# A change to a kernel

A Trainium2 kernel in raw Bass. Each change is traced through the code before it is run; then its result is given, and at the end why.

## The inputs

From the reference program:

~~~python
kernel_name = 'mk_conv_preact_d2_conv_nchw512_361ed1'
~~~

The reference program's inputs, by name, type and shape:

~~~text
x: float32 [8, 512, 32, 32]
L0_conv_Wqkv: float32 [512, 1536]
L0_conv_bqkv: float32 [1536]
L0_conv_Wout: float32 [512, 512]
L0_conv_bout: float32 [512]
L1_conv_ln_w: float32 [512]
L1_conv_ln_b: float32 [512]
L1_conv_wq: float32 [8, 64, 64]
L1_conv_wk: float32 [8, 64, 64]
L1_conv_wv: float32 [8, 64, 64]
L1_conv_w_out: float32 [512, 512]
L1_conv_b_out: float32 [512]
L1_conv_off_dw_w: float32 [64, 1, 6, 6]
L1_conv_off_dw_b: float32 [64]
L1_conv_off_pw_w: float32 [2, 64]
L1_conv_cpb_w1: float32 [128, 2]
L1_conv_cpb_b1: float32 [128]
L1_conv_cpb_w2: float32 [128, 128]
L1_conv_cpb_b2: float32 [128]
L1_conv_cpb_w3: float32 [1, 128]
L1_conv_cpb_b3: float32 [1]
~~~

## The kernel

This version passes the check below. Parts that the changes do not touch are left out, as marked.

~~~python
from contextlib import ExitStack
import concourse.bass as bass
from concourse import mybir
ALU = mybir.AluOpType
ACT = mybir.ActivationFunctionType
F32 = mybir.dt.float32
F32R = mybir.dt.float32r
BF16 = mybir.dt.bfloat16
AX = mybir.AxisListType
P = 128
B, C, HW = 8, 512, 1024
CT = C // P
HEADS, D = 8, 64
PAIRS = HEADS // 2
KT = HW // P
# ... lines 16 to 24 left out
STEPS = PAIRS * KT
OUTS = STEPS // 2
# ... lines 27 to 62 left out
def build(nc, x, wqkv, bqk, bv, wo0, bo0, lnw, lnb, lnwt, lnbt, wqT, wkT, wvT, woT, bo1, dww, dwb, pwT,
          w1T, b1, w2T, b2, w3c, b3, c_ident, c_gavg, c_gxy, c_grid, out):
    with ExitStack() as ctx:
        def sb(name, shape, dt=F32):
            return ctx.enter_context(nc.sbuf_tensor(name, shape, dt))
        def sem(name):
            return ctx.enter_context(nc.semaphore(name))
# ... lines 70 to 91 left out
        IDENT = sb("ident", [P, P])
# ... lines 93 to 96 left out
        AT_QK = SBUF_END - 32768
# ... lines 98 to 107 left out
        X = at("x_image", [P, CT, HW], AT_QK)
# ... lines 109 to 165 left out
        RC = sb("recips", [P, 2, 4])
        RB = sb("recips_b", [P, 2, 256])
# ... lines 168 to 172 left out
        WT = sb("pixel_weights_T", [P, PXT, CT, 32])
        KV = sb("sampled", [P, CT, 64])
        KZR = sb("k_blocks", [P, CT * WIN * 8 + 16])
        KZ = KZR[:, 0:CT * WIN * 8].rearrange("p (t u e) -> p t u e", t=CT, u=WIN)
        VZ = sb("v_blocks", [P, CT, P])
        FP = sb("log_parts", [64, 3, P], BF16)
        FR = sb("log_rest", [64, P])
        SM = sb("sim", [P, PXT * CT, 8])
        SMX = sb("sim_max", [P, 64])
        SMS = sb("sim_sum", [P, 64])
        PS = ctx.enter_context(nc.psum_tensor("banks", [P, 8, 512], F32))
        BIG = PS[:, 0:4].rearrange("p (r s) n -> p r (s n)", r=2)
        TB = PS[:, 4:6]
        TB_ALL = TB.rearrange("p s n -> p (s n)")
        OB = PS[:, 6]
        MB = PS[:, 7]
        GSO = OB[:, 256:264]
        GSM = MB[:, 0:8]
        OM_ALL = PS[:, 6:8].rearrange("p s n -> p (s n)")
        rows_dram = nc.dram_tensor("mlp_rows", [ROWS, PTS, WIN * C], BF16).ap()
        w1_dram = nc.dram_tensor("mlp_w1_dram", [3, ROWS, P], BF16).ap()
        rc_dram = nc.dram_tensor("recips_dram", [2, 4, P], F32).ap()
        wqk_dram = nc.dram_tensor("wqk_split", [PAIRS, 2, P, 2, CT, P], F32).ap()
        wo_dram = nc.dram_tensor("wo_split_dram", [2, P, 2, CT, C], F32).ap()
        wv_dram = nc.dram_tensor("wv_split", [P, 2, CT, C], F32).ap()
        x2_dram = nc.dram_tensor("x2_dram", [B, P, CT, HW], F32).ap()
        zeroed = sem("zeroed")
        w_in = sem("w_in")
        w1_out = sem("w1_out")
        w1_in = sem("w1_in")
        w1_split = sem("w1_split")
        w_ready = sem("w_ready")
        full = [sem("ring_full0"), sem("ring_full1")]
        free = [sem("ring_free0"), sem("ring_free1")]
        x_in = sem("x_in")
# ... lines 208 to 220 left out
        gn_sum = sem("gn_sum")
        gn_var = sem("gn_var")
        gn_rstd = sem("gn_rstd")
# ... lines 224 to 239 left out
        qk_split_hi = sem("qk_split_hi")
        qk_split = sem("qk_split")
        split_out = sem("split_out")
        wv_in = sem("wv_in")
        wq_in = [sem("wq_in0"), sem("wq_in1")]
        q_hi = sem("q_hi")
        k_hi = sem("k_hi")
        mx = sem("mx")
        t_full = sem("turned_full")
        t_free = [sem("turned_free0"), sem("turned_free1")]
        piece_full = sem("piece_full")
        piece_hi = sem("piece_hi")
        piece_free = sem("piece_free")
# ... lines 253 to 258 stand in the diff
        wo1_in = sem("wo1_in")
        xr_in = [sem("xr_in0"), sem("xr_in1"), sem("xr_in2"), sem("xr_in3")]
        x2_out = sem("x2_out")
        gn2_ready = sem("gn2_ready")
        gnorm_dve = sem("gnorm_dve")
        gnorm_act = sem("gnorm_act")
        ln_var = sem("ln_var")
        ln_rstd = sem("ln_rstd")
        ln_ready = sem("ln_ready")
        xp_done = sem("xp_done")
        xp_mul = sem("xp_mul")
        xp_affine = sem("xp_affine")
        conv_done = sem("conv_done")
# ... lines 272 to 284 left out
        vz_done = sem("vz_done")
# ... lines 286 to 310 left out
        dve_step = sem("dve_step")
# ... lines 312 to 314 left out
        def wait_full(eng, name):
            eng.wait_ge(full[USE[name] % 2], USE[name] // 2 + 1)
# ... lines 317 to 325 left out
        def wait_after(eng, s, count):
            if count > 0:
                eng.wait_ge(s, count)
# ... lines 329 to 342 left out
        def h2_bank(c):
            return (TB[:, 0], TB[:, 1], MB)[c % 3]
        block = ctx.enter_context(nc.Block())
        @block.sync
        def _(sp):
            loads = [(BQK[:], bqk), (BO0[:], bo0), (BO1[:], bo1),
# ... lines 349 to 351 left out
                     (IDENT[:], c_ident), (GXY[:], c_gxy), (GRID[:], c_grid)]
# ... lines 353 to 355 left out
            for t in range(CT):
                sp.dma_start(X[:, t], x[0].rearrange("(t p) n -> p t n", p=P)[:, t]).then_inc(x0_in[t], 16)
# ... lines 358 to 390 left out
                sp.dma_start(W1R[32 * s:32 * s + 3 * ROWS], w1_dram.rearrange("i b m -> (i b) m")).then_inc(w1_in, 16)
            sp.wait_ge(split_out, 48)
            def load_wq(c, i):
                g = 2 * PAIRS * i + c
                if c < 2 and i:
                    sp.wait_ge(piece_full, (i - 1) * MAXES + (10 if c == 0 else 12))
                elif c in (2, 3) and i:
                    wait_full(sp, ("q" if c == 2 else "k", 0, i))
                elif c >= 4:
                    sp.wait_ge(piece_full, i * MAXES + (c - 4) * 2 + 2)
                sp.dma_start(WQ[:, g % 2].bitcast(F32), wqk_dram[c // 2, c % 2]).then_inc(wq_in[g % 2], 16)
            load_wq(2, 0)
            load_wq(3, 0)
# ... lines 404 to 414 stand in the diff
                                 rc_dram[b, 2 * h:2 * h + 2].rearrange("m q -> (m q)").partition_broadcast(D))\
                        .then_inc(rb_in[b], 16)
            def rows_to_dram(j):
                sp.wait_ge(e_done, 6 * (j + 1))
                if j:
                    rows_landed(sp, j)
                for s in range(PTS):
                    sp.dma_start(rows_dram[0:6, s].rearrange("b (o n) -> o b n", n=C), E[s:64:PTS]).then_inc(rows_out, 16)
            def load_rows(part, j):
                sp.wait_ge(rows_out, (j + 1) * 16 * PTS)
                cols = (slice(0, FIRST_ROWS), slice(FIRST_ROWS, WIN * C))[part]
                for s in range(4):
                    for d in range(3):
# ... lines 428 to 430 left out
                sp.wait_ge(x2_out, 64 * (j + 1))
                for t in range(CT):
                    sp.dma_start(XR[:, t], x2_dram[j, :, t]).then_inc(xr_in[t], 16)
            def load_wo1(j):
                sp.wait_ge(l3_done, j * WIN + WIN)
                sp.wait_ge(wo_out, 32)
                sp.dma_start(WO1[:].bitcast(F32), wo_dram[1]).then_inc(wo1_in, 16)
            def store(j):
                yj = out[j].rearrange("(t p) n -> p t n", p=P)
                for t in range(CT):
                    if t < 2:
                        wait_emptied(sp, ("o1", t, j))
                    else:
# ... lines 444 to 450 stand in the diff
                    if u in (2, 6) and not i:
                        sp.wait_ge(wo_lo, 1 if u == 2 else 2)
                        sp.dma_start(wo_dram[0 if u == 2 else 1], WOS[:].bitcast(F32)).then_inc(wo_out, 16)
                    if u == 2 and not i:
                        sp.dma_start(WOR[:], woT.rearrange("(t p) n -> p t n", p=P)).then_inc(wo_raw, 16)
                    if u in (1, 3, 5, 7):
                        load_wq(4 + u // 2, i)
# ... lines 458 to 466 stand in the diff
                sp.wait_ge(av_full, i * OUTS + OUTS - 1)
                sp.wait_ge(wo_out, 16)
                sp.dma_start(WO0[:].bitcast(F32), wo_dram[0]).then_inc(wo0_in, 16)
                sp.wait_ge(av_full, i * OUTS + OUTS)
                for t in range(CT):
                    sp.dma_start(XR[:, t], x[i].rearrange("(t p) n -> p t n", p=P)[:, t]).then_inc(xr_in[t], 16)
                for t in range(CT):
                    if t == CT - 1 and i:
                        wait_full(sp, ("o0", t, i))
                        load_rows(0, i - 1)
                    wait_emptied(sp, ("o0", t, i))
                    sp.dma_start(x2_dram[i, :, t], X2[:, t]).then_inc(x2_out, 16)
                if i:
# ... lines 480 to 496 left out
        def _(pool):
# ... lines 498 to 506 left out
            rstd(GRS[:], GVE[:], CT, gn_var, gn_rstd, 1)
            for i in range(B):
                if i + 1 < B:
                    rstd(GRS[:], GVE[:], CT, gn_var, gn_rstd, 2 * i + 2)
                rstd(GRS[:], GVE[:], CT, gn_var, gn_rstd, min(2 * i + 3, 2 * B))
# ... lines 512 to 527 left out
        def _(pe):
            def project(name, weights, n0, hi, lo, dst=None, needs=None):
# ... lines 530 to 532 left out
                for k in range(CT):
                    for n in range(2):
                        if needs:
                            needs(n, k, name[2])
                        for a, half in ((0, hi), (1, hi), (0, lo)):
                            mm = pe.matmul(dst[:, 512 * n:512 * n + 512], weights[:, a, k, n0:n0 + P],
                                           half[:, k, 512 * n:512 * n + 512], start=(k == 0 and a == 0 and half is hi),
                                           stop=(k == CT - 1 and half is lo))
# ... lines 541 to 543 left out
            def project_halves(dst, weights, c, ks):
                for k in ks:
                    for a, half in ((0, XH), (0, XL), (1, XH)):
                        mm = pe.matmul(dst, weights[:, a, k], half[:, k, c:c + 512], start=(k == 0 and a == 0 and half is XH),
# ... lines 548 to 560 left out
            def scores(n, i):
# ... lines 562 to 569 left out
                for c in range(2):
                    for a, b in ((0, 2), (0, 3), (1, 2)):
                        for h in range(2):
                            rows = slice(D * h, D * h + D)
# ... lines 574 to 579 left out
            def turn(n, h, i):
                wait_emptied(pe, ("s", 2 * n + h, i))
                if h:
                    pe.wait_ge(t_free[0], i * STEPS + n + 1)
                else:
                    wait_after(pe, t_free[1], i * STEPS + n)
                    if n == 0 and i >= 2:
                        pe.wait_ge(o1d_done, i - 1)
                for kt in range(KT):
                    mm = pe.transpose(TB[:, kt // 4, kt % 4 * P:kt % 4 * P + P],
                                      PB[:, 2 * h + n % 2, kt * P:(kt + 1) * P], IDENT[:])
                mm.then_inc(t_full, 1)
            def value_product(u, half, i):
                p = u // 4
                if half == 0:
                    pe.wait_ge(t_free[0], i * STEPS + 2 * u + 2)
                    pe.wait_ge(t_free[1], i * STEPS + 2 * u + 2)
                    wait_after(pe, ot_done, i * OUTS + u)
                    if u == 0 and i:
                        pe.wait_ge(off_done, i)
                for kt in range(4 * half, 4 * half + 4):
                    for h in range(2):
                        hc = (2 * p + h) * D
                        mm = pe.matmul(OB[D * h:D * h + D, 0:256], V[:, kt, hc:hc + D], PT[:, u % 2, h, kt],
# ... lines 604 to 609 stand in the diff
                pe.wait_ge(wq_in[w], 16 * (PAIRS * i + p))
                wait_after(pe, piece_free, (i * 3 + p - 1) * PIECES + which)
                if n == 0 and i >= 2:
                    pe.wait_ge(o1c_done, i - 1)
                project_halves(MB, WQ[:, w], c, range(CT)).then_inc(piece_full, 1)
            def group_sums(k, dst, after=0):
                pe.wait_ge(gn_in, k)
                wait_after(pe, vz_done, after)
                pe.matmul(dst, GAVG[:], GST[:].rearrange("p t s -> p (t s)"), start=True, stop=True,
                          skip_group_check=True).then_inc(gn_sum, 1)
            def values(n, i):
                if n == 0:
                    pe.wait_ge(xl_done, i * CT + CT)
# ... lines 623 to 625 left out
                for s in range(2):
                    tt = 2 * n + s
                    for k in range(CT):
                        for half, a in ((XH, 0), (XH, 1), (XL, 0)):
                            mm = pe.matmul(slot(("v", n, i))[:, 512 * s:512 * s + 512], half[:, k, P * tt:P * tt + P],
                                           WV[:, a, k], start=(k == 0 and half is XH and a == 0),
                                           stop=(k == CT - 1 and half is XL))
                filled(mm, ("v", n, i))
            def offsets(j):
# ... lines 635 to 637 left out
                for t in range(CT):
                    mm = pe.matmul(OB[0:64, 4 * t:4 * t + 4], TG[:, t], PWZ[:], start=(t == 0), stop=True,
                                   skip_group_check=True)
                mm.then_inc(off_full, 1)
            def turn_weights(j):
# ... lines 643 to 645 left out
                for t in range(CT):
                    mm = pe.transpose(MB[:, P * t:P * t + P], PW[:, P * t:P * t + P], IDENT[:])
                mm.then_inc(pw_turned, 1)
            def sample(f, j):
# ... lines 650 to 652 left out
                for r in range(4):
                    for t in range(CT):
                        mm = pe.matmul(MB[32 * t:32 * t + 32, P * r:P * r + P], WT[:, 4 * f + r, t],
                                       XP[:, 4 * f + r, P * t:P * t + P], start=(r == 0), stop=True,
                                       skip_group_check=True)
                mm.then_inc(kvt_full, 1)
            def turn_rows():
                for r in range(4):
                    mm = pe.transpose(MB[:, P * r:P * r + P], PW[:, P * r:P * r + P], IDENT[:])
                return mm
            def turn_sampled(f, j):
                pe.wait_ge(kvt_done, 2 * j + f + 1)
                turn_rows().then_inc(kv_full, 1)
            def sampled_keys(j):
                pe.wait_ge(kv_done, 2 * j + 2)
                for t in range(CT):
                    mm = pe.matmul(MB[:, 64 * t:64 * t + 64], WKB[:, t], KV[:, t],
                                   start=(t == 0), stop=True, skip_group_check=True)
                mm.then_inc(kp_full, 1)
            def similarities(f, j):
                pe.wait_ge(kz_done, j + 1)
                wait_after(pe, sim_done, 2 * j + f)
                for r in range(4):
                    for t in range(CT):
                        c0 = (t * WIN + 2 * (4 * f + r)) * 8
                        mm = pe.matmul(MB[32 * t:32 * t + 32, P * r:P * r + P], KZR[:, c0:c0 + 32],
                                       A[:, t, P * (4 * f + r):P * (4 * f + r) + P], start=(r == 0), stop=True,
                                       skip_group_check=True)
                mm.then_inc(simt_full, 1)
            def turn_similarities(f, j):
                pe.wait_ge(simt_done, 2 * j + f + 1)
                turn_rows().then_inc(sim_full, 1)
            def sampled_values(j):
                pe.wait_ge(sim_done, 2 * j + 2)
                for t in range(CT):
                    mm = pe.matmul(MB[0:64, P * t:P * t + P], KV[:, t], WVB[:, t],
                                   start=(t == 0), stop=True, skip_group_check=True)
                mm.then_inc(vp_full, 1)
            def pixels(n, i):
                pe.wait_ge(gnorm_dve, 4 * i + n + 1)
                pe.wait_ge(gnorm_act, 4 * i + n + 1)
                if i:
                    if n < 2:
                        pe.wait_ge(gn_var, min(2 * i + 3, 2 * B))
# ... lines 697 to 700 left out
                for s in range(2):
                    for t in range(CT):
                        mm = pe.transpose(dst[:, 512 * s + P * t:512 * s + P * (t + 1)],
                                          A[:, t, P * (2 * n + s):P * (2 * n + s + 1)], IDENT[:])
# ... lines 705 to 708 left out
            def channel(t, i):
                pe.wait_ge(xp_done, i + 1)
                wait_free(pe, ("tc", t, i))
                for r in range(PXT):
                    mm = pe.transpose(slot(("tc", t, i))[:, P * r:P * (r + 1)], XP[:, r, P * t:P * (t + 1)], IDENT[:])
# ... lines 714 to 722 left out
            def mlp(j, i):
# ... lines 724 to 747 left out
                def mlp3(v):
                    for w in range(2):
                        pe.wait_ge(h2_done[w], j * UNITS + 2 * v + 2)
                    for s in range(4):
                        mm = pe.matmul(OB[32 * s:32 * s + 32, :], W3Z[:, 31 - v:63 - v],
                                       H2[:, (2 * v + s // 2) % 4, 512 * (s % 2):512 * (s % 2) + 512],
                                       start=(v == 0), stop=(v == WIN - 1), skip_group_check=True)
# ... lines 755 to 783 left out
            def turn_bias(j):
# ... lines 785 to 787 left out
                for t in range(CT):
                    mm = pe.transpose(TB[:, 0, P * t:P * t + P], BSR[:, P * t:P * t + P], IDENT[:])
                mm.then_inc(bt_full, 1)
            def attend(j):
                pe.wait_ge(az_done, j * 2 + 2)
                for t in range(CT):
# ... lines 794 to 796 left out
                    for r in range(PXT):
                        c0 = (r * CT + t) * P
                        mm = pe.transpose(dst[:, P * r:P * r + P], AZ[:, c0:c0 + P], IDENT[:])
# ... lines 800 to 837 left out
            group_sums(1, GSM)
            pe.wait_ge(v_split_hi, 2)
            pe.wait_ge(v_split, 2)
            for n in range(4):
                values(n, 0)
            first_pair(0, 0)
            first_pair(1, 0)
            pe.wait_ge(w_in, 16 * N_LOADS)
            pe.wait_ge(w_ready, 1)
            pe.wait_ge(w1_in, 64)
            scores(0, 0)
            for i in range(B):
                for n in range(STEPS):
                    if n + 1 < STEPS:
                        scores(n + 1, i)
# ... lines 853 to 861 stand in the diff
                        values(0, i + 1)
                    if i and n == 25:
                        turn_sampled(0, i - 1)
                    if i and n == 26:
                        turn_sampled(1, i - 1)
                    if i and n == 28:
                        turn_similarities(0, i - 1)
                    if i and n == 29:
                        turn_similarities(1, i - 1)
                    turn(n, 1, i)
                    if i and n == 1:
                        offsets(i - 1)
                    if i and n == 23:
                        turn_weights(i - 1)
                    if i and n == 24:
                        sample(0, i - 1)
                    if i and n == 25:
# ... lines 879 to 892 stand in the diff
                    values(1, i + 1)
                pe.wait_ge(wo0_in, 16 * (i + 1))
                for t in range(CT):
                    project(("o0", t, i), WO0, P * t, OTH, OTL, needs=attended if t == 0 else None)
                if i + 1 < B:
                    values(2, i + 1)
                group_sums(min(2 * i + 3, 2 * B), GSM, i)
                if i + 1 < B:
                    values(3, i + 1)
                if i:
                    mlp(i - 1, i)
                else:
                    for n in range(4):
# ... lines 906 to 937 left out
            pe.wait_ge(vz_done, B)
# ... lines 939 to 945 left out
        def _(act):
# ... lines 947 to 950 left out
            def high_piece(n, i):
# ... lines 952 to 954 left out
                act.activation(QK[:, p % 2, 2 * (which // 2), c:c + 512], MB, ACT.Identity,
# ... lines 956 to 965 left out
            def copy_turned(n, i):
                act.wait_ge(t_full, i * TILES + 2 * n + 1)
                if n % 2 == 0 and n >= 4:
                    act.wait_ge(av_full, i * OUTS + n // 2 - 1)
# ... lines 970 to 972 left out
                act.activation(PT[:, n // 2 % 2, 0, :, P * j:P * j + P],
                               TB.rearrange("p s (k q) -> p (s k) q", k=4), ACT.Copy).then_inc(t_free[0], 1)
# ... lines 975 to 978 left out
            def tanh(j):
                act.wait_ge(off_full, j + 1)
                act.activation(OFF[:], OB[0:64, 0:16], ACT.Tanh).then_inc(off_done, 1)
            def keep_sampled(f, j):
                act.wait_ge(kvt_full, 2 * j + f + 1)
                act.activation(PW[:], MB, ACT.Copy).then_inc(kvt_done, 1)
            def keep_similarities(f, j):
                act.wait_ge(simt_full, 2 * j + f + 1)
                act.activation(PW[:], MB, ACT.Copy).then_inc(simt_done, 1)
# ... lines 988 to 997 left out
            def mlp(j, i):
# ... lines 999 to 1003 left out
                for n in range(2):
                    relu1(n)
                    if i is not None:
                        act.wait_ge(tpx_full[0], 2 * (i - 1) + n + 1)
                        act.activation(XP[:, 4 * n:4 * n + 2].rearrange("p b c -> p (b c)"), TB_ALL,
                                       ACT.Copy).then_inc(tpx_done[0], 1)
# ... lines 1010 to 1021 left out
            def bias_rows(j):
                act.wait_ge(l3_done, j * WIN + WIN)
                act.activation(BSR, OB, ACT.Identity, bias=B3[:, 0:1]).then_inc(bsr_done, 1)
# ... lines 1025 to 1028 left out
            def query(t, i):
                wait_full(act, ("lq", t, i))
                freed(act.activation(A[:, t], slot(("lq", t, i)), ACT.Copy), ("lq", t, i))
            def attend(j):
                wait_full(act, ("at", 0, j))
                for a in range(4):
                    ins = act.activation(raster(AT[:, 0])[:, a], windowed(slot(("at", 0, j)))[:, a], ACT.Copy)
                freed(ins, ("at", 0, j))
                act.wait_ge(atm_full, j + 1)
                for a in range(4):
                    ins = act.activation(raster(AT[:, 2])[:, a], windowed(OM_ALL)[:, a], ACT.Copy)
                ins.then_inc(atm_done, 1)
            def apply_values(j):
                for t in range(CT):
                    if t in (0, 3):
                        wait_full(act, ("av", t, j))
                        src = slot(("av", t, j))
                    else:
                        act.wait_ge(avb_full if t == 1 else avm_full, j + 1)
                        src = TB_ALL if t == 1 else OM_ALL
                    act.activation(OLH[:, t], src, ACT.Copy).then_inc(al_hi, 1)
            def wo_high(k):
                act.wait_ge(wo_raw, 16 * (k + 1))
# ... lines 1052 to 1057 stand in the diff
                    act.wait_ge(xl_done, (i + 2) * CT)
                act.activation(OTH[:, t], OT[:, t], ACT.Copy).then_inc(ot_hi, 1)
            def x_high(t, i):
                act.wait_ge(xn, i * CT + t + 1)
                act.activation(XH[:, t], X[:, t], ACT.Copy).then_inc(xh_done, 1)
            act.wait_ge(wv_raw, 16)
            for t in range(2):
                act.activation(WV[:, 0, 2 * t:2 * t + 2], W[:, 2 * t:2 * t + 2, 2 * C:3 * C], ACT.Copy)\
                    .then_inc(v_split_hi, 1)
            for t in range(CT):
                x_high(t, 0)
            act.wait_ge(q_scaled, 1)
            for t in range(CT):
                for w, dst in enumerate((WQS, WKS)):
                    act.activation(dst[:, :, 0, t], W[:, t, C * w:C * w + C].rearrange("p (c m) -> p c m", m=P),
                                   ACT.Copy).then_inc(qk_split_hi, 1)
            act.wait_ge(w_in, 16 * N_LOADS)
            act.wait_ge(b_scaled, 1)
            high("q", 0, 0, 0, q_hi)
            high("k", 2, 4, 0, k_hi)
            for i in range(B):
                for h in range(2):
                    exp(0, h, i)
                for n in range(STEPS):
                    if i and n in (25, 26):
                        keep_sampled(n - 25, i - 1)
                    if i and n in (28, 29):
                        keep_similarities(n - 28, i - 1)
                    copy_turned(n, i)
# ... lines 1087 to 1095 stand in the diff
                        high_piece(n + 1, i)
                    if i and n == 0:
                        gelu(i - 1)
                    if i and n == 1:
                        tanh(i - 1)
                    if i and n == 4:
# ... lines 1102 to 1109 stand in the diff
                for a in range(4):
                    for t in (1, 3):
                        ins = act.activation(windowed(A[:, t])[:, a], raster(X2[:, t])[:, a], ACT.Identity,
                                             scale=GRS[:, t:t + 1], bias=GNB[:, t:t + 1])
                    ins.then_inc(gnorm_act, 1)
                for n in ((0, 2) if not i else ()):
                    wait_full(act, ("tp", n, i))
                    freed(act.activation(XP[:, 2 * n:2 * n + 2].rearrange("p b c -> p (b c)"), slot(("tp", n, i)),
                                         ACT.Copy), ("tp", n, i))
                if i:
                    mlp(i - 1, i)
                    bias_rows(i - 1)
                else:
# ... lines 1123 to 1156 left out
        def _(dve):
# ... lines 1158 to 1180 left out
            def group_parts(src, t):
                for s in range(2):
                    ins = dve.bn_stats(BNS[:, t, s], src[:, t, 512 * s:512 * s + 512])
                return ins
            def group_channels(last):
                link(last)
                dve.memset(PAUSE[:], 0.0)
                for t in range(CT):
                    ins = dve.bn_aggr(GST[:, t], BNS[:, t].rearrange("p s e -> p (s e)"))
                link(ins)
                link(dve.tensor_tensor(SQ[:], GST[:, :, 0], GST[:, :, 0], ALU.mult))
                dve.tensor_tensor(GST[:, :, 1], GST[:, :, 1], SQ[:], ALU.add).then_inc(gn_in, 1)
            def group_variance(k, src):
                dve.wait_ge(gn_sum, k)
                link(dve.tensor_copy(GSS[:].rearrange("p t s -> p (t s)"), src))
                link(dve.tensor_tensor(SQ[:], GSS[:, :, 0], GSS[:, :, 0], ALU.mult))
                link(dve.tensor_tensor(GVE[:], GSS[:, :, 1], SQ[:], ALU.subtract))
                dve.tensor_scalar(GVE[:], GVE[:], 0.0, GN_EPS, ALU.max, ALU.add).then_inc(gn_var, 1)
            def normalise(t):
                dve.tensor_scalar(X[:, t], X[:, t], GSS[:, t, 0:1], GRS[:, t:t + 1], ALU.subtract, ALU.mult)\
                    .then_inc(xn, 1)
            def x_low(t, i):
                dve.wait_ge(xh_done, i * CT + t + 1)
                dve.tensor_tensor(XL[:, t], X[:, t], XH[:, t].bitcast(F32), ALU.subtract).then_inc(xl_done, 1)
            def add_value_bias(n, i):
                wait_full(dve, ("v", n, i))
                if n == 0 and i:
                    dve.wait_ge(av_full, i * OUTS)
                freed(dve.tensor_tensor(V[:, 2 * n:2 * n + 2], slot(("v", n, i)).rearrange("p (s c) -> p s c", s=2),
                                        VB[:].unsqueeze(1).broadcast_to([P, 2, C]), ALU.add), ("v", n, i))
# ... lines 1211 to 1217 left out
            def low_piece(n, i):
# ... lines 1219 to 1221 left out
                dve.scalar_tensor_tensor(out=QK[:, p % 2, part + 1, c:c + 512], in0=MB,
                                         scalar=BQK[:, first_b + p:first_b + p + 1],
                                         in1=QK[:, p % 2, part, c:c + 512].bitcast(F32),
                                         op0=ALU.add, op1=ALU.subtract).then_inc(piece_free, 1)
            def row_max(m, i):
                wait_full(dve, ("s", m, i))
                dve.tensor_reduce(NM[:, m:m + 1], slot(("s", m, i)), AX.X, ALU.max, negate=True).then_inc(mx, 1)
            def copy_turned(n, i):
                dve.wait_ge(t_full, i * TILES + 2 * n + 2)
                if n % 2 == 0 and n >= 4:
                    dve.wait_ge(av_full, i * OUTS + n // 2 - 1)
                if n == 2 and i >= 2:
                    dve.wait_ge(y_out, 64 * (i - 1))
                j = n % 2
                dve.tensor_copy(PT[:, n // 2 % 2, 1, :, P * j:P * j + P],
                                TB.rearrange("p s (k q) -> p (s k) q", k=4)).then_inc(t_free[1], 1)
# ... lines 1238 to 1248 stand in the diff
                dve.tensor_tensor(OT[:, u // 4, 256 * (u % 4):256 * (u % 4) + 256], OB[:, 0:256], RB[:, u % 2],
                                  ALU.mult).then_inc(ot_done, 1)
            def residual(t, i):
                wait_full(dve, ("o0", t, i))
                dve.wait_ge(xr_in[t], x_loads(i))
                ins = dve.scalar_tensor_tensor(out=X2[:, t], in0=slot(("o0", t, i)), scalar=BO0[:, t:t + 1],
                                               in1=XR[:, t], op0=ALU.add, op1=ALU.add)
                freed(ins, ("o0", t, i))
                wait_emptied(dve, ("o0", t, i))
            def window(a, i):
                for t in (0, 2):
                    ins = dve.tensor_scalar(windowed(A[:, t])[:, a], raster(X2[:, t])[:, a], GSS[:, t, 0:1],
                                            GRS[:, t:t + 1], ALU.subtract, ALU.mult)
# ... lines 1262 to 1286 left out
            def convolve(n, i):
# ... lines 1288 to 1293 left out
                link(dve.tensor_tensor(prod, q, w.unsqueeze(1).broadcast_to([P, 64, 5, 5]), ALU.mult))
                ins = dve.tensor_reduce(T4[:].rearrange("p (u o) -> p u o", o=4)[:, :, n],
                                        PROD.rearrange("p (u e) -> p u e", e=25), AX.X, ALU.add)
# ... lines 1297 to 1307 left out
            def log_inputs(j):
                pos = LNI[:, 0].rearrange("p (a b) -> p a b", b=8)
                link(dve.tensor_tensor(pos, grid[:, 1:2].broadcast_to([64, 16, 8]),
                                       VXY[:].unsqueeze(2).broadcast_to([64, 16, 8]), ALU.subtract))
                link(dve.tensor_scalar(LNI[:, 1], LNI[:, 0], -1.0, 0.0, ALU.mult, ALU.max))
                dve.tensor_scalar(LNI[:, 0], LNI[:, 0], 0.0, None, ALU.max).then_inc(log_in, 1)
            def hats(j):
                link(dve.tensor_tensor(HAT[:], grid[:, 0:1].broadcast_to([64, 16, 8]),
                                       IXY[:].unsqueeze(2).broadcast_to([64, 16, 8]), ALU.subtract))
# ... lines 1317 to 1320 left out
                dve.tensor_tensor(PW[0:64].rearrange("p (g y x) -> p g y x", y=8, x=8),
                                  hat[:, :, 1].unsqueeze(3).broadcast_to([64, 8, 8, 8]),
                                  hat[:, :, 0].unsqueeze(2).broadcast_to([64, 8, 8, 8]), ALU.mult).then_inc(pw_done, 1)
# ... lines 1324 to 1331 left out
            def log_row(part, o, j):
                f = FP[:, part].rearrange("p (g o e) -> p g o e", o=2, e=8)
                src = f[:, :, o].unsqueeze(2 if o == 0 else 3).broadcast_to([64, 8, 8, 8])
                dve.tensor_copy(E[:, 2 * part + o].rearrange("p (g y x) -> p g y x", y=8, x=8), src).then_inc(e_done, 1)
            def weights_turned(j):
                dve.wait_ge(pw_turned, j + 1)
                for g in range(2):
                    src = MB[64 * g:64 * g + 64].rearrange("p (t z b u e) -> p z b t u e", t=CT, z=2, b=PXT, u=2)[:, 0]
# ... lines 1340 to 1343 left out
            def sampled(f, j):
                dve.wait_ge(kv_full, 2 * j + f + 1)
                for g in range(2):
                    src = MB[64 * g:64 * g + 64].rearrange("p (b t z u h e) -> p z t b u h e", b=4, t=CT, z=2, u=2, h=2)[:, 0]
# ... lines 1348 to 1351 left out
            def key_blocks(j):
                dve.wait_ge(kp_full, j + 1)
                for g in range(2):
                    rows = slice(64 * g, 64 * g + 64)
                    ins = dve.tensor_scalar(KZ[rows, :, :, 4 * g:4 * g + 4],
                                            MB[rows, 0:256].rearrange("p (t u e) -> p t u e", t=CT, u=WIN),
                                            D ** -0.5, None, ALU.mult)
                ins.then_inc(kz_done, 1)
            def value_blocks(j):
                dve.wait_ge(vp_full, j + 1)
                for g in range(2):
                    rows = slice(64 * g, 64 * g + 64)
                    ins = dve.tensor_copy(VZ[rows, :, rows], MB[0:64].rearrange("p (t c) -> p t c", t=CT)[:, :, rows])
                ins.then_inc(vz_done, 1)
            def sim_rows(f, j):
                dve.wait_ge(sim_full, 2 * j + f + 1)
                for w in range(2):
                    rows = slice(64 * w, 64 * w + 64)
                    ins = dve.tensor_copy(SM[rows, 16 * f:16 * f + 16],
                                          MB[rows].rearrange("p (n z u e) -> p n z u e", z=2, u=2, e=8)[:, :, 0, w])
# ... lines 1372 to 1401 left out
            def bias_softmax(j):
# ... lines 1403 to 1411 left out
                link(dve.tensor_reduce(SMX[:], sm, AX.X, ALU.max))
                dve.tensor_tensor(sm, sm, SMX[:].unsqueeze(2).broadcast_to([P, 64, 4]), ALU.subtract).then_inc(sm_in, 1)
                dve.wait_ge(sm_exp, j + 1)
                link(dve.tensor_reduce(SMS[:], sm, AX.X, ALU.add))
                link(dve.reciprocal(SMS[:], SMS[:]))
                dve.wait_ge(az_zero, j + 1)
                for w in range(2):
                    rows = slice(64 * w, 64 * w + 64)
                    dve.tensor_tensor(az_window(w), SM[rows].rearrange("p (b t) (g j) -> p b (t g) j", b=PXT, g=2),
                                      SMS[rows].rearrange("p (b g) -> p b g", b=PXT).unsqueeze(3)
                                      .broadcast_to([64, PXT, 8, 4]), ALU.mult).then_inc(az_done, 1)
# ... lines 1423 to 1459 left out
            for t in range(CT):
                dve.wait_ge(x0_in[t], 16)
                ins = group_parts(X, t)
            group_channels(ins)
            group_variance(1, GSM)
            split_values()
            dve.wait_ge(gn_rstd, 1)
            for t in range(CT):
                normalise(t)
            for t in range(CT):
                x_low(t, 0)
            dve.wait_ge(wqk_raw, 16)
            dve.tensor_scalar(W[:, :, 0:C], W[:, :, 0:C], D ** -0.5, None, ALU.mult).then_inc(q_scaled, 1)
            dve.wait_ge(w_in, 16 * N_LOADS)
            dve.tensor_scalar(BQK[:, 0:4], BQK[:, 0:4], D ** -0.5, None, ALU.mult).then_inc(b_scaled, 1)
# ... lines 1475 to 1484 left out
                add_value_bias(n, 0)
            low("q", 0, 0, 0, q_hi)
            low("k", 2, 4, 0, k_hi)
            for h in range(2):
                row_max(h, 0)
            for i in range(B):
                for n in range(STEPS):
                    if n + 1 < STEPS:
                        for h in range(2):
                            row_max(2 * n + 2 + h, i)
                    if i and n == 24:
                        weights_turned(i - 1)
                    if i and n == 25:
                        sampled(0, i - 1)
                    if i and n == 26:
                        sampled(1, i - 1)
                    if i and n == 27:
                        key_blocks(i - 1)
                    if i and n == 28:
# ... lines 1504 to 1509 stand in the diff
                        if n == 24:
                            dve.wait_ge(x_in, 16 * (i + 1))
                            group_parts(X, 0)
# ... lines 1513 to 1540 stand in the diff
                        low_piece(n + 1, i)
                    if i and n == 2:
                        sample_points(i - 1)
                    if i and n == 3:
                        log_inputs(i - 1)
                    if i and n == 4:
                        hats(i - 1)
                    if i and n == 5:
                        log_split(i - 1)
                    if i and 6 <= n < 12:
                        log_row((n - 6) // 2, (n - 6) % 2, i - 1)
                    if not i and n in (4, 10):
# ... lines 1553 to 1561 stand in the diff
                if not i:
                    dve.wait_ge(wo_out, 32)
                for t in range(CT):
                    residual(t, i)
                    ins = group_parts(X2, t)
                group_channels(ins)
                group_variance(min(2 * i + 3, 2 * B), GSM)
                if i + 1 < B:
                    add_value_bias(2, i + 1)
                dve.wait_ge(gn_rstd, min(2 * i + 3, 2 * B))
                dve.scalar_tensor_tensor(out=GNB[:], in0=GSS[:, :, 0], scalar=-1.0, in1=GRS[:], op0=ALU.mult,
                                         op1=ALU.mult).then_inc(gn2_ready, 1)
                for a in range(4):
# ... lines 1575 to 1624 left out
            key_blocks(B - 1)
# ... lines 1626 to 1639 left out
def kernel(**inputs):
# ... lines 1641 to 1652 left out
    grid = np.ascontiguousarray(np.broadcast_to(grid, (64, 16)))
# ... lines 1654 to 1690 left out
~~~

## The check

Each version is built for the chip and then run in the instruction-level simulator with its race detector on. The run must end, and the outputs must be finite and agree with the reference within bounds. A version can fail by a data race, a semaphore race, a deadlock, NaN or inf, wrong values, a read of memory that it has not written, or a refusal by the build. The simulator fills memory that was never written with NaN and refuses most reads of bytes that still belong to an earlier tile. The race detector takes semaphore waits and drains, with what follows from them, as order. Queue order serves between TensorE's matmuls and transposes, except in the row-tile case below; on another engine it does not order a compute instruction's write after an earlier compute instruction's read, whatever the distance. It also counts as data races, when nothing orders them, two engines on one PSUM bank and 32-partition quadrant, reads included; two matmuls from different row tiles of one tiling mode into one bank and quadrant; and two Pool instructions in which different Q7 cores both read or both write the same 16 partitions, the cores being counted from each operand's start partition. A wait on an engine's compute instruction covers its earlier compute instructions. Most reads of SBUF or PSUM bytes last written under another tensor's name are refused, padding included.

## Change 1, to the kernel above

~~~diff
--- before.py
+++ after.py
@@ -253,6 +253,8 @@
         av_full = sem("av_full")
         ot_done = sem("ot_done")
         rc_done = sem("rc_done")
+        rbc_full = sem("recips_spread")
+        rb_copied = sem("recips_kept")
         rc_out = [sem("rc_out0"), sem("rc_out1")]
         rb_in = [sem("rb_in0"), sem("rb_in1")]
         wo0_in = sem("wo0_in")
@@ -404,11 +406,14 @@
             wait_full(sp, ("k", 0, 0))
             sp.dma_start(WOR[:], wo0.rearrange("(t p) n -> p t n", p=P)).then_inc(wo_raw, 16)
             def recips_around(u, i):
-                b, k = u % 2, u // 2
+                b, k, uses = u % 2, u // 2, i * (OUTS // 2 - u % 2)
                 sp.wait_ge(rc_done, i * OUTS + u + 1)
                 sp.dma_start(rc_dram[b].rearrange("m q -> q m"), RC[:, b], allow_slow_non_contiguous=True)\
                     .then_inc(rc_out[b], 16)
-                sp.wait_ge(rc_out[b], i * 128 + 16 * k + 16)
+                if u == 10 and i + 1 < B:
+                    wait_full(sp, ("s", 47, i))
+                    sp.dma_start(X[:], x[i + 1].rearrange("(t p) n -> p t n", p=P)).then_inc(x_in, 16)
+                sp.wait_ge(rc_out[b], 16 * (uses + k + 1))
                 wait_after(sp, ot_done, i * OUTS + u - 1)
                 for h in range(2):
                     sp.dma_start(RB[D * h:D * h + D, b],
@@ -444,7 +449,7 @@
                         sp.wait_ge(o1c_done if t == 2 else o1d_done, j + 1)
                     sp.dma_start(yj[:, t], XR[:, t]).then_inc(y_out, 16)
             for i in range(B):
-                for u in range(OUTS):
+                for u in range(OUTS - 1):
                     recips_around(u, i)
                     if u == 5 and i:
                         rows_to_dram(i - 1)
@@ -458,9 +463,6 @@
                     if i + 1 < B:
                         if u in (9, 11):
                             load_wq(u // 2 - 4, i + 1)
-                        if u == 10:
-                            wait_full(sp, ("s", 47, i))
-                            sp.dma_start(X[:], x[i + 1].rearrange("(t p) n -> p t n", p=P)).then_inc(x_in, 16)
                         if u == 12 and i:
                             sp.wait_ge(kvt_full, 2 * i)
                             sp.dma_start(WV[:].bitcast(F32), wv_dram).then_inc(wv_in, 16)
@@ -604,6 +606,16 @@
                                        start=(kt == 0), stop=(kt == KT - 1))
                 if half == 1:
                     mm.then_inc(av_full, 1)
+            def spread_recips(i):
+                pe.wait_ge(rc_done, i * OUTS + OUTS)
+                wait_after(pe, vz_done, i)
+                for j in range(2):
+                    for h in range(2):
+                        m = 2 * h + j
+                        mm = pe.matmul(MB[D * h:D * h + D, P * j:P * j + P],
+                                       RC[:, 1, m:m + 1].broadcast_to([P, D]), IDENT[:], start=(j == 0), stop=True,
+                                       skip_group_check=True)
+                mm.then_inc(rbc_full, 1)
             def piece(n, i):
                 p, which = piece_of(n)
                 w, c = which // 2, 512 * (which % 2)
@@ -853,9 +865,12 @@
                     turn(n, 0, i)
                     if n == 0:
                         piece(0, i)
+                    if i + 1 < B and n == 26:
+                        group_sums(2 * i + 2, GSO)
                     if n >= 2 and n % 2 == 0:
-                        for half in range(2):
-                            value_product(n // 2 - 1, half, i)
+                        value_product(n // 2 - 1, 0, i)
+                    if (2 <= n < 24 and n % 2 == 0) or (n > 24 and n % 2):
+                        value_product(n // 2 - 1, 1, i)
                     if piece_of(n + 1):
                         piece(n + 1, i)
                     if i + 1 < B and n == STEPS - 1:
@@ -879,14 +894,13 @@
                         sample(1, i - 1)
                     if i and n == 26:
                         sampled_keys(i - 1)
-                    if i + 1 < B and n == 26:
-                        group_sums(2 * i + 2, GSO)
                     if i and n == 27:
                         similarities(0, i - 1)
                     if i and n == 28:
                         similarities(1, i - 1)
                     if i and n == 30:
                         sampled_values(i - 1)
+                spread_recips(i)
                 for half in range(2):
                     value_product(OUTS - 1, half, i)
                 if i + 1 < B:
@@ -1052,6 +1066,10 @@
                 if k:
                     act.wait_ge(wo_out, 16 * k)
                 act.activation(WOS[:, 0], WOR[:], ACT.Copy).then_inc(wo_hi, 1)
+            def keep_recips(i):
+                act.wait_ge(rbc_full, i + 1)
+                act.wait_ge(ot_done, i * OUTS + OUTS - 2)
+                act.activation(RB[:, 1], MB[:, 0:256], ACT.Copy).then_inc(rb_copied, 1)
             def attended_high(t, i):
                 act.wait_ge(ot_done, i * OUTS + 4 * (t + 1))
                 if t == 0 and i + 1 < B:
@@ -1087,9 +1105,9 @@
                     if n + 1 < STEPS:
                         for h in range(2):
                             exp(n + 1, h, i)
-                    if i + 1 < B and n in (28, 29):
-                        x_high(2 * (n - 28), i + 1)
-                        x_high(2 * (n - 28) + 1, i + 1)
+                    if i + 1 < B and n in (27, 28):
+                        x_high(2 * (n - 27), i + 1)
+                        x_high(2 * (n - 27) + 1, i + 1)
                     if n == 0:
                         high_piece(0, i)
                     if piece_of(n + 1):
@@ -1102,8 +1120,10 @@
                         log(i - 1)
                     if not i and n in (4, 10):
                         wo_high(n // 10)
-                for t in range(CT):
+                for t in range(CT - 1):
                     attended_high(t, i)
+                keep_recips(i)
+                attended_high(CT - 1, i)
                 act.wait_ge(gn2_ready, i + 1)
                 if not i:
                     act.wait_ge(wo_out, 32)
@@ -1238,11 +1258,14 @@
             def recips(u, i):
                 for h in range(2):
                     wait_emptied(dve, ("s", 4 * u + 2 + h, i))
-                wait_after(dve, rc_out[u % 2], i * 128 + 16 * (u // 2))
+                wait_after(dve, rc_out[u % 2], 16 * (i * (OUTS // 2 - u % 2) + u // 2))
                 dve.reciprocal(RC[:, u % 2].rearrange("p (h j) -> p h j", h=2),
                                SS[:, 4 * u:4 * u + 4].rearrange("p (j h) -> p h j", h=2)).then_inc(rc_done, 1)
             def outputs(u, i):
-                dve.wait_ge(rb_in[u % 2], i * 256 + 32 * (u // 2) + 32)
+                if u == OUTS - 1:
+                    dve.wait_ge(rb_copied, i + 1)
+                else:
+                    dve.wait_ge(rb_in[u % 2], 32 * (i * (OUTS // 2 - u % 2) + u // 2 + 1))
                 dve.wait_ge(av_full, i * OUTS + u + 1)
                 if u == 8 and i:
                     dve.wait_ge(rows_out, 16 * PTS * i)
@@ -1504,6 +1527,8 @@
                         sim_rows(0, i - 1)
                     if i and n == 29:
                         sim_rows(1, i - 1)
+                    if n == STEPS - 1:
+                        recips(OUTS - 1, i)
                     if i and n == 31:
                         value_blocks(i - 1)
                     if i + 1 < B:
@@ -1513,28 +1538,30 @@
                             group_parts(X, 1)
                         if n == 25:
                             group_parts(X, 2)
+                            group_channels(group_parts(X, 3))
                         if n == 26:
-                            group_channels(group_parts(X, 3))
+                            group_variance(2 * i + 2, GSO)
                         if n == 27:
-                            group_variance(2 * i + 2, GSO)
+                            normalise(1)
                         if n == 28:
                             normalise(2)
                             normalise(3)
                         if n == 29:
                             x_low(0, i + 1)
-                            x_low(1, i + 1)
                         if n == 30:
                             x_low(2, i + 1)
                             x_low(3, i + 1)
                     if n % 2:
-                        recips(n // 2, i)
+                        if n < STEPS - 1:
+                            recips(n // 2, i)
                         if n >= 3:
                             outputs(n // 2 - 1, i)
                     copy_turned(n, i)
-                    if i + 1 < B and n == 27:
+                    if i + 1 < B and n == 26:
                         dve.wait_ge(gn_rstd, 2 * i + 2)
                         normalise(0)
-                        normalise(1)
+                    if i + 1 < B and n == 29:
+                        x_low(1, i + 1)
                     if n == 0:
                         low_piece(0, i)
                     if piece_of(n + 1):
@@ -1553,9 +1580,9 @@
                         wo_low(n // 10)
                 for t in range(CT - 1):
                     attended_low(t, i)
+                outputs(OUTS - 1, i)
                 if i + 1 < B:
                     add_value_bias(0, i + 1)
-                outputs(OUTS - 1, i)
                 attended_low(CT - 1, i)
                 if i + 1 < B:
                     add_value_bias(1, i + 1)
~~~

### Trace

1. Hunks in order.
- New semaphores `rbc_full`, `rb_copied`.
- `recips_around`: `rc_out` wait rewritten with `uses`; the load of `X` (image i+1) moves inside, at u == 10.
- SP loop runs u = 0..14; the old `X` load is removed.
- New PE `spread_recips`: four matmuls into `MB` (bank 7) from `RC[:, 1]` and `IDENT`.
- PE loop: `group_sums(2i+2, GSO)` moves to before `value_product` at n == 26; half 1 gets a new condition.
- `spread_recips(i)` is called after the step loop.
- New ACT `keep_recips`: `MB[:, 0:256]` to `RB[:, 1]`.
- `x_high` moves to n = 27, 28; `keep_recips` goes before `attended_high(3)`.
- DVE: counts in `recips` and `outputs`; `recips(15)` earlier; group statistics one step earlier; `normalise`/`x_low` spread out; `outputs(15)` before `add_value_bias(0)`.

2. Constants. PAIRS 4, KT 8, STEPS 32, OUTS 16. Per image slot 0 has 8 DRAM trips (u = 0..14 even), slot 1 has 7 (u = 1..13). `uses` = 8i or 7i agrees.

3. `rc_out`, `rb_in`. SP at i=0, u=1 waits 16; at i=1, u=1, 16(7+1) = 128, after 8 increments. DVE `recips(15, 0)` waits 16·7 = 112, the store of u=13, which last read `RC[:, 1]`. `recips(1, 1)` also waits 112; the reader to fear is `spread_recips(0)`, and DVE has passed `rb_copied`, which follows `rbc_full`. `outputs(1, 1)` waits 32·8 = 256: 7 trips plus one, 32 each. The counts agree. SP's reload of `RB[:, 1]` at u=1 waits `ot_done` ≥ 16i, that is `outputs(15, i-1)`, which follows `keep_recips`.

4. Are all halves of `value_product` issued? Half 0: n even, 2..30, u = 0..14. Half 1: n even 2..22 gives u = 0..10; n = 25, 27, 29, 31 give u = 11, 12, 13, 14. u=15 comes after the loop. `av_full` still counts 16. Between halves of u=12 nothing printed writes bank 6: `group_sums` at n=26 precedes half 0, whose `start=(kt == 0)` clears bits but leaves the data of columns 256:264 (the Trainium skill, "PSUM — Partial Sum Buffer").

5. Does the later `av_full` lock anything? `copy_turned(n)` for even n waits `av_full` ≥ n/2−1: n=26 needs u=11, issued at PE step 25 after `turn(25,0)`; n=28 needs u=12 (step 27); n=30 needs u=13 (step 29). DVE `outputs(11)` at step 25 precedes `copy_turned(25)`; half 1 of u=11 precedes `turn(25,1)`, and `turn(25,0)` needs only DVE `copy_turned(24)`. No cycle there.

6. Bank 6, `GSO = OB[:, 256:264]`, shares bank and all quadrants with `OB[:, 0:256]`; two engines there unordered count as a race.
(a) PE write of `GSO` against DVE `outputs(11)`: `group_sums` waits `gn_in` ≥ 2i+2, incremented by `group_channels` at DVE step 25. In that step the `if i + 1 < B` block comes before `if n % 2: ... outputs(n // 2 - 1, i)`. So `gn_in` does not cover `outputs(11)`. The other cover: PE `turn(26,0)` waits `t_free[1]` ≥ 32i+26, from DVE `copy_turned(25)`, which follows `outputs(11)` in the stream. `group_sums` follows `turn(26,0)`, so this closes.

7. (b) DVE read of `GSO` against PE writes of u=12. PE step 26: `turn(26,0)`, `group_sums`, `value_product(12,0)`. The waits of half 0: `t_free[0]`, `t_free[1]` ≥ 32i+26 (copies of step 25) and `ot_done` ≥ 16i+12 (`outputs(11)`, DVE step 25). DVE step 26: `group_variance(2i+2, GSO)` waits `gn_sum` and then runs `tensor_copy(GSS, src)` out of bank 6. Is the copy ordered with the eight matmuls of half 0?
- Copy before matmuls: every wait of half 0 is met by step-25 instructions, which precede the copy. No order.
- Matmuls before copy: `gn_sum` is attached to the `group_sums` matmul, which is issued before half 0. The earlier DVE waits in step 26 are `row_max(54, 55)`, on `scores(27)`, issued before `turn(26,0)`, and `sampled(1)`, only for i ≥ 1.

8. For i ≥ 1, `sampled(1, i-1)` waits `kv_full` ≥ 2j+2 from `turn_sampled(1, i-1)`, which PE issues at n=26 after `value_product(12,0)` (line 862 onward follows that hunk). That wait covers half 0, so those images are ordered. Half 1, kept until step 27, follows the copy in any case: `turn(27,0)` waits `t_free[1]` ≥ 32i+27 from `copy_turned(26)`, which follows the copy.

9. For i = 0, `if i and n == 26` is false: DVE makes no such wait. `i + 1 < B` holds, so `group_sums(2, GSO)` and `group_variance(2, GSO)` run. `link` is left out; it takes a DVE instruction, and `dve_step` is the only printed hint of it. With the printed lines, DVE reads bank 6 columns 256:264 on 128 partitions right after `gn_sum` reaches 2, while PE starts `OB[0:64, 0:256]` and `OB[64:128, 0:256]` at once, its waits already met. The same PSUM page states that disjoint columns of one bank and quadrant still collide. In the old order `group_sums` came at the end of step 26, after both halves of u=12, and u=13 waited on copies of step 27, after the read. This is an unordered pair at image 0, step 26.

10. `X` load. It waits `("s", 47)` as before, now between the `RC` store and the `rc_out` wait; `scores(23)` is already behind `rc_done` of step 21 or close after, with no dependence on SP's later lines in what is printed. DVE at step 24 waits `x_in`.

11. `gn_rstd`, `normalise`, `x_high`. `xn` order stays 0 (step 26), 1 (27), 2, 3 (28). ACT step 27 waits `xn` for t=1 after `copy_turned(27)` and `exp(28)`; DVE `normalise(1)` at step 27 needs only `row_max` and `key_blocks`. ACT step 28 needs `normalise(3)`, before DVE `copy_turned(28)`. `x_low` order 0, 1, 2, 3 holds. Whether `XH` is still read by a `piece` depends on `piece_of`, which is left out.

12. `spread_recips`. Output (m, n) = `RC[n, 1, 2h+j]`, placed at partitions 64h, columns 128j: the layout of the DRAM broadcast. `start=(j == 0)` clears each half's quadrants; j=1 finds clear bits and overwrites. `MB` was last read by `value_blocks(i-1)`, covered by `vz_done` ≥ i. `recips(15)` needs `exp(31)` only. The zero-step stationary operand `broadcast_to([P, D])`: the Trainium skill does not say whether it is accepted; a refusal at build is possible.

13. `keep_recips` waits `ot_done` ≥ 16i+14, `outputs(13)`, last reader of `RB[:, 1]`. The next PE write of `MB`, `group_sums(…, GSM, i)`, waits `gn_in` from DVE after `outputs(15)`, hence after `rb_copied`. ACT's `attended_high(0)` needs `xl_done` from step 30, which precedes it.

14. Weighing. Counts and cycles close. A build refusal of the broadcast operand would come first but is only possible. The bank-6 pair at image 0, step 26, DVE's `GSO` copy against `value_product(12, 0, 0)`, has no printed wait in either direction on any schedule. The forecast is a data race through a PSUM bank conflict.

Verdict before the run: it fails with a data race (chance of passing: 12 in 100).

### Result

The version failed with a data race.

~~~text
PsumBankConflict: PSUM bank conflict (core 0): DVE READ(banks) and the earlier PE WRITE(banks) both use PSUM bank 6, partitions 0-31, and nothing orders them: the earlier instruction is PE instruction #1249 and engine DVE is only synchronized with PE instructions through #1242.
Prior Instruction I-3262 :  PE Matmult out=[dt.float32@banks_set+3072:[[4096, 64], [1, 256]]] in=[dt.float32@exps_turned_56_set+768:[[8192, 128], [1, 256]], dt.float32@values_54_set+1920:[[4096, 128], [1, 64]]] start_tensor_calc=False stop_tensor_calc=False tile_size=(128, 64) tile_position=(0, 0) 
Current Instruction I-28338 : DVE TensorCopy wait:S[gn_sum]>=2 out=[dt.float32@group_stats_set:[[8, 128], [1, 8]]] in=[dt.float32@banks_set+3328:[[4096, 128], [1, 8]]]  update:S[dve_step]++1
~~~

## Trying a fix

Step 9 found it: `gn_sum>=2` marks image 0; offset 3328 is `GSO`; the PE write at 3072 reads V offset 1920, so `kt` 3, head 6, u=12. PE needs `gn_var` there, but only for image 0: later, `sampled(1, i-1)` needs `turn_sampled`, issued after half 0, and would deadlock.

~~~diff
--- before.py
+++ after.py
@@ -868,4 +868,6 @@
                     if i + 1 < B and n == 26:
                         group_sums(2 * i + 2, GSO)
+                        if not i:
+                            pe.wait_ge(gn_var, 2)
                     if n >= 2 and n % 2 == 0:
                         value_product(n // 2 - 1, 0, i)
~~~

`gn_var` reaches 2 on the last instruction of `group_variance(2, GSO)`, after the copy from bank 6, so half 0 of u=12 starts later. DVE needs only `scores(27)` and `group_sums` before that, both already issued, so no cycle appears. Images 1 to 6 keep the `kv_full` order. The remaining risk is a second fault in the moved `x_high` or `spread_recips` that this one hid. Chance of passing: 85 in 100.

The patched version passed the check.

The run passed, so the `gn_var` wait closes the fault in the check; it was not run on a chip. It is a cure: for image 0, half 0 of u=12 now follows the copy out of bank 6. Nothing of the change is undone. Only image 0's overlap of `group_variance` with that half, and with the PE work queued behind it, is given up. In the try, V offset 1920 alone gives u=12 to 15; the stream picks u=12, whose half 0 follows `group_sums`. That no cycle appears rests also on the left-out `link` and `piece_of`; the run bears it out. The same wait could stand in `value_product` under `if half == 0`, for u=12 of image 0.

## Why change 1 failed

The rule is in the message and in the Trainium skill, "PSUM — Partial Sum Buffer": two engines on one bank and quadrant need an order, even on disjoint columns. Before the change `group_sums` came after both halves, so `gn_sum` covered them, and the next value product waited for a copy issued after the read.

On a chip, overlapping accesses raise `PSUM_COLLISION` and the reader mostly gets wrong data (not run).

The trace in hindsight. Steps 7 and 9 decided it, with step 8 showing why image 0 alone lacks the `kv_full` cover. Two uses of "only" are false as written, though neither touches the fault. In step 5, `turn(25,0)` also waits in `wait_emptied(pe, ("s", 2 * n + h, i))`. In step 12, `recips(15)` also waits on `rc_out[1]`, as step 3 itself counts. Step 12 also overlooks image 0, which has no `value_blocks(i-1)` and no `vz_done` wait; there the `rc_done` wait follows DVE's earlier reads of `MB`. The result settles step 12's doubt: the build accepted `broadcast_to([P, D])`, and the patched version keeps `spread_recips`. The message shows the copy with its wait on `gn_sum` and DVE only synchronized with PE instructions through #1242, which settles step 9's note on the left-out `link`. Step 10 ("or close after") rested on a guess, step 11 on the left-out `piece_of`, and step 13's "next PE write of `MB`" on the left-out `slot`.

To carry over. When a matmul whose result shares a PSUM bank and quadrant with another output is moved earlier in the PE stream, check that each PE write into that bank and quadrant issued after it is ordered with the other engine's read of that result, even on disjoint columns. Check the first image separately, where `if i` waits are absent.
